# Earlier input loads and statistics in the opening slots, and attention tiles rescheduled around the first and last batches

A Trainium2 kernel in raw Bass, reviewed for correctness before it was run.

## The reference

~~~python
import numpy as np
import jax
import jax.numpy as jnp
def _softmax(x, axis=-1):
    return jax.nn.softmax(x, axis=axis)
def _gelu(x):
    return jax.nn.gelu(x, approximate=True)
def _silu(x):
    return jax.nn.silu(x)
def _sigmoid(x):
    return jax.nn.sigmoid(x)
def _layernorm(x, axis=-1, eps=1e-5):
    m = jnp.mean(x, axis=axis, keepdims=True)
    v = jnp.var(x, axis=axis, keepdims=True)
    return (x - m) / jnp.sqrt(v + eps)
def _scatter_add(tgt, idx, src, axis=0):
    return tgt.at[idx].add(src)
def _segment_sum(src, seg, n):
    return jax.ops.segment_sum(src, seg, n)
kernel_name = 'mk_adj_preln_d1_adj_1024_567e30'
def setup_inputs(seed: int = 0):
    np.random.seed(seed)
    _w = jnp.asarray
    def _rec_inputs():
        import jax
        import jax.numpy as jnp
        _gk = jax.random.key(seed)
        x = -0.0003929 + 0.9999 * jax.random.normal(jax.random.fold_in(_gk, 1), (32, 512, 1024), jnp.float32)
        _a = jax.random.bernoulli(jax.random.fold_in(_gk, 2), 0.0625, (512, 512))
        _a = jnp.logical_or(_a, jnp.swapaxes(_a, -1, -2))
        _a = jnp.logical_or(_a, jnp.eye(512, dtype=bool))
        _af = _a.astype(jnp.float32)
        _af = _af * jax.random.uniform(jax.random.fold_in(_gk, 3), (512, 512), jnp.float32, 0.05, 0.198159)
        adj = _af
        return x, adj
    x, adj = _rec_inputs()
    def _L0_gnn_setup():
        import jax, jax.numpy as jnp
        import numpy as np
        NEG_SLOPE = 0.01
        key = jax.random.key(seed)
        k1, k2, k3, k4, k5 = jax.random.split(key, 5)
        B, C, N, O = (32, 512, 1024, 512)
        x = jax.random.normal(k1, (B, C, N), dtype=jnp.float32)
        wq = jax.random.normal(k2, (C,), dtype=jnp.float32) * (1.0 / np.sqrt(C))
        wk = jax.random.normal(k3, (C,), dtype=jnp.float32) * (1.0 / np.sqrt(C))
        wm = jax.random.normal(k4, (O, C), dtype=jnp.float32) * (1.0 / np.sqrt(C))
        bm = jax.random.normal(k5, (O,), dtype=jnp.float32) * 0.01
        return {'x': x, 'wq': wq, 'wk': wk, 'wm': wm, 'bm': bm}
    _L0_gnn_all = _L0_gnn_setup()
    _L0_gnn_in = {k: v for k, v in _L0_gnn_all.items() if k in ('wq', 'wk', 'bm', )}
    del _L0_gnn_all
    return {
        "x": x,
        "adj": adj,
        "L0_gnn_wq": _L0_gnn_in["wq"],
        "L0_gnn_wk": _L0_gnn_in["wk"],
        "L0_gnn_bm": _L0_gnn_in["bm"],
    }
def reference(x, adj, L0_gnn_wq, L0_gnn_wk, L0_gnn_bm):
    import jax
    import jax.numpy as jnp
    def _L0_gnn_ref(x, wq, wk, wm, bm):
        import jax, jax.numpy as jnp
        import numpy as np
        NEG_SLOPE = 0.01
        q = jnp.einsum('c,bcn->bn', wq, x)
        k = jnp.einsum('c,bcn->bn', wk, x)
        scores = q[:, None, :] + k[:, :, None]
        scores = jnp.where(scores > 0, scores, NEG_SLOPE * scores)
        att = jax.nn.softmax(scores, axis=-1)
        agg = jnp.einsum('bcn,bmn->bcm', x, att)
        out = jnp.einsum('oc,bcm->bom', wm, agg) + bm[None, :, None]
        return jax.nn.relu(out)
    h = jnp.maximum(_layernorm(x, axis=-1), 0.0)
    x = x + _L0_gnn_ref(h, L0_gnn_wq, L0_gnn_wk, adj, L0_gnn_bm)
    return x
_drawn_inputs = setup_inputs
def setup_inputs(seed=0):
    import zlib
    import numpy as np
    out = dict(_drawn_inputs(seed))
    spreads = {}
    factors = {'L0_gnn_wq': 8.0, 'L0_gnn_wk': 8.0, 'L0_gnn_bm': 8.0}
    for name, (base, spread) in spreads.items():
        noise = np.random.default_rng([zlib.crc32(name.encode()), seed]).standard_normal(out[name].shape)
        drawn = base * np.exp(spread * noise) if base else spread * noise
        out[name] = jnp.asarray(drawn.astype(out[name].dtype))
    for name, factor in factors.items():
        out[name] = (out[name] * factor).astype(out[name].dtype)
    return out
~~~

## The kernel before

This version passed the check below.

~~~python
import concourse.bass as bass
from concourse import mybir
from contextlib import ExitStack
def preln_graph_attention_kernel(
    nc: bass.Bass,
    x: bass.AP,
    adj: bass.AP,
    wq: bass.AP,
    wk: bass.AP,
    bm: bass.AP,
    out: bass.AP,
):
    f32, f16, bf16, u32 = mybir.dt.float32, mybir.dt.float16, mybir.dt.bfloat16, mybir.dt.uint32
    ALU = mybir.AluOpType
    ACT = mybir.ActivationFunctionType
    AX = mybir.AxisListType
    NB, C, N = x.shape
    O = adj.shape[0]
    P = 128
    CT, OT, NT = C // P, O // P, N // P
    MH = 512
    HALVES = N // MH
    GROUPS = HALVES * OT
    XS = 3
    OB = 4
    WC = O + 2
    WB = WC // 2
    EPS = 1e-5
    SLOPE = 0.01
    ATT_SCALE = 2.0 ** 15
    Z_CAP = 80.0
    MIN_SCALE = 2.0 ** -120
    EXPONENT_BITS = 0x7F800000
    q_dram = nc.dram_tensor("q_row", [N], f32).ap()
    ab_dram = nc.dram_tensor("ab_rows", [2, N], f32).ap()
    ctx = ExitStack()
    with ctx:
        def sb(name, shape, dt):
            return ctx.enter_context(nc.sbuf_tensor(name, shape, dt))
        def sem(name):
            return ctx.enter_context(nc.semaphore(name))
        x_sb = sb("x_sb", [P, XS, CT, N], f32)
        h_sb = sb("h_sb", [P, 2, CT, N], f16)
        y_sb = sb("y_sb", [P, 2, 2, NT, WC], f16)
        att_sb = sb("att_sb", [P, 2, 2, NT, N], f16)
        w_sb = sb("w_sb", [P, 2, CT, WC], f16)
        rows = sb("rows", [P, 2, N], f32)
        xn = sb("xn", [P, 2, N], f32)
        att_a = sb("att_a", [P, 2, N], f32)
        att_f = sb("att_f", [P, 2, N], f32)
        unused = sb("unused", [P, 2, N], bf16)
        stats = sb("stats", [P, CT, 2, 6], f32)
        mean_var = sb("mean_var", [P, CT, 2], f32)
        var_eps = sb("var_eps", [P, CT], f32)
        minus_half = sb("minus_half", [P, CT], f32)
        minus_one = sb("minus_one", [P, CT], f32)
        three_halves = sb("three_halves", [P, CT], f32)
        eps = sb("eps", [P, CT], f32)
        rs0 = sb("rs0", [P, CT], f32)
        rs1 = sb("rs1", [P, CT], f32)
        rs2 = sb("rs2", [P, CT], f32)
        rs3 = sb("rs3", [P, CT], f32)
        rstd = sb("rstd", [P, CT], f32)
        shift = sb("shift", [P, CT], f32)
        qk_col = sb("qk_col", [P, 2, 2, NT], f32)
        qmax = sb("qmax", [P, 3], f32)
        z_col = sb("z_col", [P, 2, NT], f32)
        r_col = sb("r_col", [P, NT], f32)
        e_col = sb("e_col", [P, 2, NT], f32)
        den = sb("den", [P, NT], f32)
        rden = sb("rden", [P, NT], f32)
        ab_col = sb("ab_col", [P, 2, NT], f32)
        bias = sb("bias", [P, OT], f32)
        out_scale = sb("out_scale", [P, OT], f32)
        qk_scale = sb("qk_scale", [P, 2], f32)
        prep = att_sb[:, 0, :, :, :].rearrange("p a t m -> p (a t m)").bitcast(f32)
        adj_f = prep[:, 0:OT * C].rearrange("p (o c) -> p o c", o=OT)
        adj_s = prep[:, OT * C:2 * OT * C].rearrange("p (o c) -> p o c", o=OT)
        qk_all = prep[:, 2 * OT * C:2 * OT * C + 2 * C].rearrange("p (j c) -> p j c", j=2)
        at = 2 * OT * C + 2 * C
        ident = prep[:, at:at + P]
        qk_w = prep[:, at + P:at + P + 2 * CT].rearrange("p (j c) -> p j c", j=2)
        qk_ws = prep[:, at + P + 8:at + P + 8 + 2 * CT].rearrange("p (j c) -> p j c", j=2)
        amax = prep[:, at + P + 16:at + P + 22]
        amax_g = prep[:, at + P + 24:at + P + 30]
        pow2 = prep[:, at + P + 32:at + P + 38]
        inv2 = prep[:, at + P + 40:at + P + 46]
        h_one = att_sb[:, 1, :, 0:CT, :]
        psY = ctx.enter_context(nc.psum_tensor("psY", [P, 2, 2, 512], f32))
        psO = ctx.enter_context(nc.psum_tensor("psO", [P, OB, MH], f32))
        x_loaded = [[sem(f"x_loaded{o}_{p}") for p in range(2)] for o in range(CT)]
        x_stored = [sem(f"x_stored{o}") for o in range(OT)]
        s_adj = [sem(f"adj_loaded{o}") for o in range(OT)]
        s_w = sem("vectors_loaded")
        s_prep = sem("prep_step")
        s_ident = sem("ident_ready")
        s_const = sem("const_ready")
        s_wT = sem("adj_transposed")
        s_whi = sem("w_hi_ready")
        s_w_ready = sem("w_ready")
        s_stats = sem("stats_ready")
        s_mv = sem("mean_var_ready")
        s_rs = sem("rstd_step")
        s_rstd = sem("rstd_ready")
        s_xn = sem("xn_ready")
        s_hhi = sem("h_hi_ready")
        s_h = sem("h_ready")
        s_ydone = sem("y_done")
        s_yhi = sem("y_hi_ready")
        s_y = sem("y_ready")
        s_qk = sem("qk_ready")
        s_qout = sem("q_in_dram")
        s_qbc = sem("q_spread")
        s_qmax = sem("qmax_step")
        s_z = sem("z_step")
        s_e = sem("e_ready")
        s_den = sem("den_ready")
        s_rden = sem("rden_ready")
        s_ab = sem("ab_ready")
        s_about = sem("ab_in_dram")
        s_abbc = sem("ab_spread")
        s_a = sem("att_a_ready")
        s_af = sem("att_f_ready")
        s_ahi = sem("att_hi_ready")
        s_att = sem("att_ready")
        s_odone = sem("out_done")
        s_relu = sem("relu_ready")
        s_added = sem("residual_added")
        block = ctx.enter_context(nc.Block())
        def slots(eng, slot):
            for s in (-1, 0, 1):
                slot(s, s % 2)
            with eng.Fori(0, (NB - 4) // 2) as i:
                for par in range(2):
                    slot(eng.snap(2 * i + (2 + par)), par)
            for s in (NB - 2, NB - 1):
                slot(s, s % 2)
        def ahead(s):
            return NB - 1 - s if isinstance(s, int) else 2
        def is_slot(s, *which):
            return isinstance(s, int) and s in which
        def tiles_before(b):
            return 0 if is_slot(b, 0, 1) else NT // 2
        def x_tile(b, o, lo=0, hi=N):
            if isinstance(b, int):
                return x_sb[:, b % XS, o, lo:hi]
            return x_sb[:, bass.ds(b, 1), o, lo:hi]
        def x_slot(eng, b):
            return b if isinstance(b, int) else eng.snap(b % XS)
        def h_of(b):
            return h_one if is_slot(b, 1) else h_sb
        def flat(b, ap):
            return ap if isinstance(b, int) else ap.rearrange("p (a n) -> p a n", a=1)
        @block.sync
        def _(sp):
            for o in range(OT):
                sp.dma_start(adj_f[:, o, :], adj[o * P:(o + 1) * P, :]).then_inc(s_adj[o], 16)
            def load_x(b, par, stored):
                xs = x_slot(sp, b)
                for o in range(CT):
                    if not is_slot(b, 0, 1, 2):
                        sp.wait_ge(x_stored[o], stored)
                    src = x[b, o * P:(o + 1) * P, :] if isinstance(b, int) else \
                        x[bass.ds(b, 1), o * P:(o + 1) * P, :].rearrange("b p n -> p b n")
                    sp.dma_start(x_tile(xs, o), src).then_inc(x_loaded[o][par], 16)
            load_x(0, 0, 0)
            load_x(1, 1, 0)
            def slot(s, par):
                xs = None if is_slot(s, -1) else x_slot(sp, s)
                if ahead(s) >= 2 and not is_slot(s, -1):
                    load_x(s + 2, par, s * 16)
                if ahead(s) >= 1:
                    sp.wait_ge(s_qk, s + 2)
                    sp.dma_start(q_dram.rearrange("(p t) -> p t", t=NT), qk_col[:, 1 - par, 0, :]).then_inc(s_qout, 16)
                    if not is_slot(s, -1):
                        sp.wait_ge(s_att, (s + 1) * NT)
                        sp.nop(nofuse=True)
                    sp.wait_ge(s_qout, (s + 2) * 16)
                    sp.dma_start(rows[:, 0, :], q_dram.rearrange("(a n) -> a n", a=1).broadcast_to([P, N]))\
                      .then_inc(s_qbc, 16)
                    sp.wait_ge(s_ab, s + 2)
                    sp.dma_start(ab_dram.rearrange("j (p t) -> p j t", t=NT), ab_col[:, :, :]).then_inc(s_about, 16)
                    sp.wait_ge(s_about, (s + 2) * 16)
                    sp.dma_start(rows[:, :, :],
                                 ab_dram.rearrange("(a j) n -> a j n", a=1).broadcast_to([P, 2, N]))\
                      .then_inc(s_abbc, 16)
                if not is_slot(s, -1):
                    for o in range(OT):
                        sp.wait_ge(s_added, s * GROUPS + (CT + GROUPS - OT + o + 1))
                        dst = out[s, o * P:(o + 1) * P, :] if isinstance(s, int) else \
                            out[bass.ds(s, 1), o * P:(o + 1) * P, :].rearrange("b p n -> p b n")
                        sp.dma_start(dst, x_tile(xs, o)).then_inc(x_stored[o], 16)
            slots(sp, slot)
            for o in range(OT):
                sp.wait_ge(x_stored[o], 16 * NB)
        @block.gpsimd
        def _(pool):
            nc.gpsimd.memset(ident, 0.0).then_inc(s_ident, 1)
            nc.gpsimd.memset(minus_half[:, :], -0.5)
            nc.gpsimd.memset(minus_one[:, :], -1.0)
            nc.gpsimd.memset(three_halves[:, :], 1.5)
            nc.gpsimd.memset(eps[:, :], EPS).then_inc(s_const, 1)
            pool.wait_ge(s_ident, 1)
            nc.gpsimd.affine_select(out=ident, in_=ident, compare_op=ALU.not_equal, fill=1.0, base=0,
                                    pattern=[[-1, P]], channel_multiplier=1).then_inc(s_ident, 1)
            pool.wait_ge(s_const, 1)
            def inverse_root(b):
                STEPS = 8
                pool.wait_ge(s_mv, b + 1)
                nc.gpsimd.tensor_tensor(var_eps[:, :], mean_var[:, :, 1], eps[:, :], ALU.add).then_inc(s_rs, 1)
                pool.wait_ge(s_rs, b * STEPS + 1)
                nc.gpsimd.tensor_tensor(rs0[:, :], var_eps[:, :], minus_half[:, :], ALU.pow).then_inc(s_rs, 1)
                pool.wait_ge(s_rs, b * STEPS + 2)
                nc.gpsimd.tensor_tensor(rs1[:, :], var_eps[:, :], rs0[:, :], ALU.mult).then_inc(s_rs, 1)
                pool.wait_ge(s_rs, b * STEPS + 3)
                nc.gpsimd.tensor_tensor(rs2[:, :], rs1[:, :], rs0[:, :], ALU.mult).then_inc(s_rs, 1)
                pool.wait_ge(s_rs, b * STEPS + 4)
                nc.gpsimd.tensor_tensor(rs3[:, :], rs2[:, :], minus_half[:, :], ALU.mult).then_inc(s_rs, 1)
                pool.wait_ge(s_rs, b * STEPS + 5)
                nc.gpsimd.tensor_tensor(rs1[:, :], rs3[:, :], three_halves[:, :], ALU.add).then_inc(s_rs, 1)
                pool.wait_ge(s_rs, b * STEPS + 6)
                nc.gpsimd.tensor_tensor(rstd[:, :], rs1[:, :], rs0[:, :], ALU.mult).then_inc(s_rs, 1)
                pool.wait_ge(s_rs, b * STEPS + 7)
                nc.gpsimd.tensor_tensor(rs3[:, :], mean_var[:, :, 0], rstd[:, :], ALU.mult).then_inc(s_rs, 1)
                pool.wait_ge(s_rs, b * STEPS + 8)
                nc.gpsimd.tensor_tensor(shift[:, :], rs3[:, :], minus_one[:, :], ALU.mult).then_inc(s_rstd, 1)
            inverse_root(0)
            def slot(s, par):
                if ahead(s) >= 2:
                    inverse_root(s + 2)
            slots(pool, slot)
        @block.scalar
        def _(act):
            for j, w in enumerate((wq, wk)):
                act.dma_start(qk_all[:, j, :], w.rearrange("(a c) -> a c", a=1).broadcast_to([P, C])).then_inc(s_w, 16)
            for j, w in enumerate((wq, wk)):
                act.dma_start(qk_w[:, j, :], w.rearrange("(t p) -> p t", p=P), allow_slow_non_contiguous=True)\
                   .then_inc(s_w, 16)
            act.dma_start(bias[:, :], bm.rearrange("(t p) -> p t", p=P), allow_slow_non_contiguous=True)\
               .then_inc(s_w, 16)
            for c in range(CT):
                act.wait_ge(s_wT, CT)
                nc.scalar.activation(w_sb[:, 0, c, 0:O], psO[:, c, :], ACT.Copy).then_inc(s_whi, 1)
            def h_hi(b, o, xs):
                if o == 0:
                    act.wait_ge(s_rstd, b + 1)
                if not is_slot(b, 0, 1):
                    act.wait_ge(s_h, b * CT + (o - 1))
                    nc.scalar.activation(flat(b, xn[:, o % 2, :]), x_tile(xs, o), ACT.Identity,
                                         bias=shift[:, o:o + 1], scale=rstd[:, o:o + 1]).then_inc(s_xn, 1)
                nc.scalar.activation(flat(b, h_of(b)[:, 0, o, :]), x_tile(xs, o), ACT.Relu,
                                     bias=shift[:, o:o + 1], scale=rstd[:, o:o + 1]).then_inc(s_hhi, 1)
            def exps(b, par):
                q = qk_col[:, par, 0, :]
                act.wait_ge(s_z, b * 2 + 2)
                nc.scalar.activation(rows[:, 1, :], rows[:, 0, :], ACT.Exp, bias=qmax[:, 2:3], scale=SLOPE)
                nc.scalar.activation(r_col[:, :], z_col[:, 1, :], ACT.Exp)
                nc.scalar.activation(rows[:, 0, :], rows[:, 0, :], ACT.Exp, bias=qmax[:, 1:2]).then_inc(s_e, 1)
                nc.scalar.activation(e_col[:, 0, :], q, ACT.Exp, bias=qmax[:, 1:2])
                nc.scalar.activation(e_col[:, 1, :], q, ACT.Exp, bias=qmax[:, 2:3], scale=SLOPE).then_inc(s_e, 1)
            def att_a_part(b, par, t):
                if t == 0:
                    act.wait_ge(s_e, b * 2 + 2)
                    act.wait_ge(s_abbc, b * 16 + 16)
                if not (is_slot(b, 0) and t < 2):
                    act.wait_ge(s_af, b * NT + (t - 1))
                nc.scalar.activation(att_a[:, t % 2, :], rows[:, 0, :], ACT.Copy,
                                     scale=e_col[:, 0, t:t + 1]).then_inc(s_a, 1)
            def att_hi(b, par, t):
                act.wait_ge(s_af, b * NT + (t + 1))
                nc.scalar.activation(att_sb[:, par, 0, t, :], att_f[:, t % 2, :], ACT.Copy).then_inc(s_ahi, 1)
            def att_steps(b, par, lo, hi):
                for t in range(lo, hi, 2):
                    for step in (att_a_part, att_hi):
                        for u in (t, t + 1):
                            step(b, par, u)
                            yield
            def y_hi(b, par, t):
                act.wait_ge(s_ydone, b * NT + (t + 1))
                nc.scalar.activation(y_sb[:, par, 0, t, :].rearrange("p (j c) -> p j c", j=2),
                                     psY[:, t % 2, :, 0:WB], ACT.Copy).then_inc(s_yhi, 1)
            def relu(s, g):
                act.wait_ge(s_odone, s * GROUPS + (g + 1))
                nc.scalar.activation(psO[:, g % OB, :], psO[:, g % OB, :], ACT.Relu,
                                     bias=bias[:, g % OT:g % OT + 1],
                                     scale=out_scale[:, g % OT:g % OT + 1]).then_inc(s_relu, 1)
            for o in range(CT):
                h_hi(0, o, 0)
            def slot(s, par):
                if is_slot(s, -1):
                    for t in range(NT):
                        y_hi(0, 0, t)
                        if t >= 4:
                            h_hi(1, t - 4, 1)
                    return
                steps = att_steps(s, par, tiles_before(s), NT)
                for t in range(NT if ahead(s) >= 1 else 0):
                    if is_slot(s, 0) and t == 2:
                        exps(0, 0)
                    if not is_slot(s, 0):
                        next(steps, None)
                        if tiles_before(s) == 0:
                            next(steps, None)
                    y_hi(s + 1, 1 - par, t)
                for _ in steps:
                    pass
                xs = x_slot(act, s + 2) if ahead(s) >= 2 else None
                relu(s, 0)
                if is_slot(s, 0):
                    for g in (1, 2, 3):
                        relu(s, g)
                    for o in range(CT):
                        h_hi(2, o, xs)
                    relu(s, 4)
                    exps(1, 1)
                else:
                    if ahead(s) >= 1:
                        exps(s + 1, 1 - par)
                    relu(s, 1)
                    if ahead(s) >= 2:
                        h_hi(s + 2, 0, xs)
                        h_hi(s + 2, 1, xs)
                    relu(s, 2)
                    if ahead(s) >= 2:
                        h_hi(s + 2, 2, xs)
                        h_hi(s + 2, 3, xs)
                    relu(s, 3)
                    relu(s, 4)
                if ahead(s) >= 1:
                    steps = att_steps(s + 1, 1 - par, 0, tiles_before(s + 1))
                    for _ in range(4):
                        next(steps, None)
                    relu(s, 5)
                    for _ in steps:
                        pass
                else:
                    relu(s, 5)
                relu(s, 6)
                relu(s, 7)
            slots(act, slot)
        @block.vector
        def _(dve):
            def layer_stats(b, par, o, xs):
                dve.wait_ge(x_loaded[o][par], b * 8 + (16 - 8 * par))
                for j in range(2):
                    step = nc.vector.bn_stats(stats[:, o, j, :], x_tile(xs, o, j * 512, (j + 1) * 512))
                if o < CT - 1:
                    return
                step.then_inc(s_stats, 1)
                dve.wait_ge(s_stats, b + 1)
                dve.nop(nofuse=True)
                for o in range(CT):
                    step = nc.vector.bn_aggr(mean_var[:, o, :], stats[:, o, :, :].rearrange("p a b -> p (a b)"))
                step.then_inc(s_mv, 1)
            def layer_norm(b, o):
                if o == 0:
                    dve.wait_ge(s_rstd, b + 1)
                if not (b == 0 and o < 2):
                    dve.wait_ge(s_h, b * CT + (o - 1))
                nc.vector.tensor_scalar(xn[:, o % 2, :], x_tile(b, o), mean_var[:, o, 0:1], rstd[:, o:o + 1],
                                        ALU.subtract, ALU.mult).then_inc(s_xn, 1)
            def h_lo(b, o):
                dve.wait_ge(s_xn, b * CT + (o + 1))
                dve.wait_ge(s_hhi, b * CT + (o + 1))
                nc.vector.scalar_tensor_tensor(h_of(b)[:, 1, o, :], xn[:, o % 2, :], 0.0,
                                               h_of(b)[:, 0, o, :], ALU.max, ALU.subtract).then_inc(s_h, 1)
            for o in range(OT):
                dve.wait_ge(s_adj[o], 16)
                nc.vector.reduce_max(amax[:, o:o + 1], adj_f[:, o, :], AX.X, apply_absolute_value=True)
            dve.wait_ge(s_w, 16 * 5)
            for j in range(2):
                step = nc.vector.reduce_max(amax[:, OT + j:OT + j + 1], qk_all[:, j, :], AX.X,
                                            apply_absolute_value=True)
            step.then_inc(s_prep, 1)
            dve.wait_ge(s_prep, 1)
            nc.vector.tensor_scalar(amax_g, amax, MIN_SCALE, None, ALU.max).then_inc(s_prep, 1)
            dve.wait_ge(s_prep, 2)
            nc.vector.tensor_scalar(pow2.bitcast(u32), amax_g.bitcast(u32), EXPONENT_BITS, None,
                                    ALU.bitwise_and).then_inc(s_prep, 1)
            dve.wait_ge(s_prep, 3)
            nc.vector.reciprocal(inv2, pow2).then_inc(s_prep, 1)
            nc.vector.tensor_scalar(out_scale[:, :], pow2[:, 0:OT], 1.0 / ATT_SCALE, None, ALU.mult)
            nc.vector.tensor_copy(qk_scale[:, :], pow2[:, OT:OT + 2])
            dve.wait_ge(s_prep, 4)
            for o in range(OT):
                nc.vector.tensor_scalar(adj_s[:, o, :], adj_f[:, o, :], inv2[:, o:o + 1], None, ALU.mult)
            for j in range(2):
                step = nc.vector.tensor_scalar(qk_ws[:, j, :], qk_w[:, j, :], inv2[:, OT + j:OT + j + 1], None,
                                               ALU.mult)
            step.then_inc(s_prep, 1)
            dve.wait_ge(s_prep, 5)
            w_vec = [w_sb[:, i, :, O:WC].rearrange("p c j -> p j c") for i in range(2)]
            nc.vector.tensor_copy(w_vec[0], qk_ws).then_inc(s_prep, 1)
            layer_stats(0, 0, 0, 0)
            dve.wait_ge(s_prep, 6)
            nc.vector.tensor_tensor(w_vec[1], qk_ws, w_vec[0], ALU.subtract)
            for o in range(1, CT):
                layer_stats(0, 0, o, 0)
            for c in range(CT):
                dve.wait_ge(s_whi, c + 1)
                nc.vector.tensor_tensor(w_sb[:, 1, c, 0:O], psO[:, c, :], w_sb[:, 0, c, 0:O], ALU.subtract)\
                  .then_inc(s_added, 1)
            for o in (0, 2):
                for step in (layer_norm, h_lo):
                    step(0, o)
                    step(0, o + 1)
            def y_lo(b, par, t):
                dve.wait_ge(s_yhi, b * NT + (t + 1))
                step = nc.vector.tensor_tensor(qk_col[:, par, :, t], psY[:, t % 2, 1, WB - 2:WB], qk_scale[:, :],
                                               ALU.mult)
                if t == NT - 1:
                    step.then_inc(s_qk, 1)
                nc.vector.tensor_tensor(y_sb[:, par, 1, t, :].rearrange("p (j c) -> p j c", j=2),
                                        psY[:, t % 2, :, 0:WB],
                                        y_sb[:, par, 0, t, :].rearrange("p (j c) -> p j c", j=2),
                                        ALU.subtract).then_inc(s_y, 1)
            def q_max(b, par):
                dve.wait_ge(s_qbc, b * 16 + 16)
                nc.vector.reduce_max(qmax[:, 0:1], rows[:, 0, :], AX.X).then_inc(s_qmax, 1)
                dve.wait_ge(s_qmax, b + 1)
                nc.vector.tensor_scalar(z_col[:, 0, :], qk_col[:, par, 1, :], qmax[:, 0:1], 1.0 - SLOPE,
                                        ALU.add, ALU.mult).then_inc(s_z, 1)
                nc.vector.tensor_scalar(qmax[:, 1:2], qmax[:, 0:1], -1.0, None, ALU.mult)
                nc.vector.tensor_scalar(qmax[:, 2:3], qmax[:, 0:1], -SLOPE, None, ALU.mult)
                dve.wait_ge(s_z, b * 2 + 1)
                nc.vector.tensor_scalar(z_col[:, 1, :], z_col[:, 0, :], Z_CAP, None, ALU.min).then_inc(s_z, 1)
            def denominator(b, t):
                if t == 0:
                    dve.wait_ge(s_e, b * 2 + 1)
                if not (is_slot(b, 0) and t < 2):
                    dve.wait_ge(s_den, b * NT + (t - 1))
                nc.vector.scalar_tensor_tensor(unused[:, t % 2, :], rows[:, 0, :], r_col[:, t:t + 1],
                                               rows[:, 1, :], ALU.mult, ALU.max,
                                               accum_out=den[:, t:t + 1]).then_inc(s_den, 1)
            def a_and_b(b):
                dve.wait_ge(s_den, b * NT + NT)
                nc.vector.reciprocal(rden[:, :], den[:, :]).then_inc(s_rden, 1)
                dve.wait_ge(s_rden, b + 1)
                nc.vector.tensor_scalar(ab_col[:, 1, :], rden[:, :], ATT_SCALE, None, ALU.mult)
                nc.vector.scalar_tensor_tensor(ab_col[:, 0, :], rden[:, :], ATT_SCALE, r_col[:, :],
                                               ALU.mult, ALU.mult).then_inc(s_ab, 1)
            def att_sum(b, par, t):
                if t == 0:
                    dve.wait_ge(s_e, b * 2 + 2)
                dve.wait_ge(s_a, b * NT + (t + 1))
                if not (is_slot(b, 0) and t < 2):
                    dve.wait_ge(s_att, b * NT + (t - 1))
                nc.vector.scalar_tensor_tensor(att_f[:, t % 2, :], rows[:, 1, :], e_col[:, 1, t:t + 1],
                                               att_a[:, t % 2, :], ALU.mult, ALU.max).then_inc(s_af, 1)
            def att_lo(b, par, t):
                dve.wait_ge(s_ahi, b * NT + (t + 1))
                nc.vector.tensor_tensor(att_sb[:, par, 1, t, :], att_f[:, t % 2, :],
                                        att_sb[:, par, 0, t, :], ALU.subtract).then_inc(s_att, 1)
            def att_steps(b, par, lo, hi):
                for t in range(lo, hi, 2):
                    for step in (att_sum, att_lo):
                        for u in (t, t + 1):
                            step(b, par, u)
                            yield
            def add(s, g, xs):
                half, o = divmod(g, OT)
                dve.wait_ge(s_relu, s * GROUPS + (g + 1))
                xt = x_tile(xs, o, half * MH, (half + 1) * MH)
                nc.vector.tensor_tensor(xt, flat(s, psO[:, g % OB, :]), xt, ALU.add).then_inc(s_added, 1)
            def slot(s, par):
                if is_slot(s, -1):
                    for t in range(NT):
                        y_lo(0, 0, t)
                        if t < CT:
                            layer_stats(1, 1, t, 1)
                        elif t < CT + 2:
                            o = (t - CT) * 2
                            for step in (layer_norm, h_lo):
                                step(1, o)
                                step(1, o + 1)
                    return
                steps = att_steps(s, par, tiles_before(s), NT)
                for t in range(NT if ahead(s) >= 1 else 0):
                    if is_slot(s, 0):
                        if t == 1:
                            q_max(0, 0)
                        if 3 <= t < 7:
                            denominator(0, 2 * (t - 3))
                            denominator(0, 2 * (t - 3) + 1)
                        if t == 7:
                            a_and_b(0)
                    else:
                        next(steps, None)
                        if tiles_before(s) == 0:
                            next(steps, None)
                    y_lo(s + 1, 1 - par, t)
                for _ in steps:
                    pass
                xs = x_slot(dve, s)
                if ahead(s) >= 2:
                    xs2 = x_slot(dve, s + 2)
                    for o in range(CT):
                        layer_stats(s + 2, par, o, xs2)
                if is_slot(s, 0):
                    for g in range(4):
                        add(s, g, xs)
                    for o in range(CT):
                        h_lo(2, o)
                    q_max(1, 1)
                    add(s, 4, xs)
                    for t in range(NT):
                        denominator(1, t)
                    a_and_b(1)
                    for g in range(5, GROUPS):
                        add(s, g, xs)
                    return
                if ahead(s) >= 1:
                    q_max(s + 1, 1 - par)
                add(s, 0, xs)
                if ahead(s) >= 1:
                    for t in range(NT // 2):
                        denominator(s + 1, t)
                add(s, 1, xs)
                if ahead(s) >= 1:
                    for t in range(NT // 2, NT):
                        denominator(s + 1, t)
                    a_and_b(s + 1)
                add(s, 2, xs)
                if ahead(s) >= 2:
                    h_lo(s + 2, 0)
                    h_lo(s + 2, 1)
                add(s, 3, xs)
                if ahead(s) >= 2:
                    h_lo(s + 2, 2)
                    h_lo(s + 2, 3)
                if ahead(s) >= 1:
                    steps = att_steps(s + 1, 1 - par, 0, tiles_before(s + 1))
                    for g in (4, 5):
                        for _ in range(4):
                            next(steps, None)
                        add(s, g, xs)
                else:
                    add(s, 4, xs)
                    add(s, 5, xs)
                add(s, 6, xs)
                add(s, 7, xs)
            slots(dve, slot)
        @block.tensor
        def _(pe):
            pe.wait_ge(s_ident, 2)
            pe.wait_ge(s_prep, 5)
            for c in range(CT):
                for o in range(OT):
                    step = nc.tensor.transpose(psO[:, c, o * P:(o + 1) * P], adj_s[:, o, c * P:(c + 1) * P], ident)
                step.then_inc(s_wT, 1)
            pe.wait_ge(s_added, CT)
            def y_gemm(b, par):
                for t in range(NT):
                    if not (is_slot(b, 0) and t < 2):
                        pe.wait_ge(s_y, b * NT + (t - 1))
                    for c in range(CT):
                        if t == 0:
                            pe.wait_ge(s_h, b * CT + (c + 1))
                        for n, (hp, wp) in enumerate(((0, 0), (0, 1), (1, 0))):
                            for j in range(2):
                                step = nc.tensor.matmul(psY[:, t % 2, j, 0:WB], h_of(b)[:, hp, c, t:N:NT],
                                                        w_sb[:, wp, c, j * WB:(j + 1) * WB],
                                                        start=(c == 0 and n == 0), stop=(c == CT - 1 and n == 2))
                    step.then_inc(s_ydone, 1)
            def out_part(s, par, g, t):
                half, o = divmod(g, OT)
                if t == 0:
                    pe.wait_ge(s_added, s * GROUPS + (g + 1))
                if g == 0:
                    pe.wait_ge(s_y, s * NT + (t + 1))
                    pe.wait_ge(s_att, s * NT + (t + 1))
                for n, (yp, ap) in enumerate(((0, 0), (0, 1), (1, 0))):
                    step = nc.tensor.matmul(psO[:, g % OB, :], y_sb[:, par, yp, t, o * P:(o + 1) * P],
                                            att_sb[:, par, ap, t, half * MH:(half + 1) * MH],
                                            start=(t == 0 and n == 0), stop=(t == NT - 1 and n == 2))
                if t == NT - 1:
                    step.then_inc(s_odone, 1)
            def out_gemm(s, par):
                if tiles_before(s) == 0:
                    for t in range(NT):
                        for g in range(OT):
                            out_part(s, par, g, t)
                for g in range(OT if tiles_before(s) == 0 else 0, GROUPS):
                    for t in range(NT):
                        out_part(s, par, g, t)
            def slot(s, par):
                if ahead(s) >= 1:
                    y_gemm(s + 1, 1 - par)
                if not is_slot(s, -1):
                    out_gemm(s, par)
            slots(pe, slot)
_INS = ['x', 'adj', 'L0_gnn_wq', 'L0_gnn_wk', 'L0_gnn_bm']
def kernel(**inputs):
    import numpy as _np
    import concourse.bacc as _bacc
    from concourse import mybir as _mybir
    from concourse.bass_utils import run_bass_kernel_spmd as _run
    nc = _bacc.Bacc("TRN2", target_bir_lowering=False, num_devices=1)
    arrays, args = {}, []
    for name in _INS:
        a = _np.ascontiguousarray(inputs[name])
        arrays[f"in_{name}_dram"] = a
        args.append(nc.dram_tensor(f"in_{name}_dram", a.shape, _mybir.dt.from_np(a.dtype), kind="ExternalInput").ap())
    shape = _np.shape(inputs['x'])
    args.append(nc.dram_tensor("out_0_dram", shape, _mybir.dt.float32, kind="ExternalOutput").ap())
    preln_graph_attention_kernel(nc, *args)
    r = _run(nc, [arrays], core_ids=[0])
    return r.results[0]["out_0_dram"]
~~~

## The change

The change shortens the pipeline's ramp-up and drain. It fetches the third batch into the free third `x_sb` slot during the prologue, and moves its layer statistics ahead of batch 0's attention tiles. It spreads batch 1's normalisation more evenly over slot -1 and starts batch 1's attention steps two y tiles later in slot 1. In slot 30 it builds all eight attention tiles of the last batch, so slot 31 can go straight to the output matmuls.

~~~diff
--- before.py
+++ after.py
@@ -139,9 +139,13 @@
             return NB - 1 - s if isinstance(s, int) else 2
         def is_slot(s, *which):
             return isinstance(s, int) and s in which
         def tiles_before(b):
-            return 0 if is_slot(b, 0, 1) else NT // 2
+            return 0 if is_slot(b, 0, 1) else NT if is_slot(b, NB - 1) else NT // 2
+        def steps_before_y(s, t):
+            if tiles_before(s) > 0:
+                return 1
+            return 0 if is_slot(s, 0) or t < 2 else 3
         def x_tile(b, o, lo=0, hi=N):
             if isinstance(b, int):
                 return x_sb[:, b % XS, o, lo:hi]
             return x_sb[:, bass.ds(b, 1), o, lo:hi]
@@ -157,18 +161,19 @@
                 sp.dma_start(adj_f[:, o, :], adj[o * P:(o + 1) * P, :]).then_inc(s_adj[o], 16)
             def load_x(b, par, stored):
                 xs = x_slot(sp, b)
                 for o in range(CT):
-                    if not is_slot(b, 0, 1, 2):
+                    if not is_slot(b, *range(XS)):
                         sp.wait_ge(x_stored[o], stored)
                     src = x[b, o * P:(o + 1) * P, :] if isinstance(b, int) else \
                         x[bass.ds(b, 1), o * P:(o + 1) * P, :].rearrange("b p n -> p b n")
                     sp.dma_start(x_tile(xs, o), src).then_inc(x_loaded[o][par], 16)
             load_x(0, 0, 0)
             load_x(1, 1, 0)
+            load_x(2, 0, 0)
             def slot(s, par):
                 xs = None if is_slot(s, -1) else x_slot(sp, s)
-                if ahead(s) >= 2 and not is_slot(s, -1):
+                if ahead(s) >= 2 and not is_slot(s, -1, 0):
                     load_x(s + 2, par, s * 16)
                 if ahead(s) >= 1:
                     sp.wait_ge(s_qk, s + 2)
                     sp.dma_start(q_dram.rearrange("(p t) -> p t", t=NT), qk_col[:, 1 - par, 0, :]).then_inc(s_qout, 16)
@@ -289,19 +294,17 @@
             def slot(s, par):
                 if is_slot(s, -1):
                     for t in range(NT):
                         y_hi(0, 0, t)
-                        if t >= 4:
-                            h_hi(1, t - 4, 1)
+                        if 2 <= t < 2 + CT:
+                            h_hi(1, t - 2, 1)
                     return
                 steps = att_steps(s, par, tiles_before(s), NT)
                 for t in range(NT if ahead(s) >= 1 else 0):
                     if is_slot(s, 0) and t == 2:
                         exps(0, 0)
-                    if not is_slot(s, 0):
+                    for _ in range(steps_before_y(s, t)):
                         next(steps, None)
-                        if tiles_before(s) == 0:
-                            next(steps, None)
                     y_hi(s + 1, 1 - par, t)
                 for _ in steps:
                     pass
                 xs = x_slot(act, s + 2) if ahead(s) >= 2 else None
@@ -465,15 +468,15 @@
             def slot(s, par):
                 if is_slot(s, -1):
                     for t in range(NT):
                         y_lo(0, 0, t)
-                        if t < CT:
-                            layer_stats(1, 1, t, 1)
-                        elif t < CT + 2:
-                            o = (t - CT) * 2
-                            for step in (layer_norm, h_lo):
-                                step(1, o)
-                                step(1, o + 1)
+                        if t < 2:
+                            layer_stats(1, 1, 2 * t, 1)
+                            layer_stats(1, 1, 2 * t + 1, 1)
+                        elif t < 6:
+                            step = (layer_norm, h_lo)[t % 2]
+                            for o in range(2):
+                                step(1, (t - 2) // 2 * 2 + o)
                     return
                 steps = att_steps(s, par, tiles_before(s), NT)
                 for t in range(NT if ahead(s) >= 1 else 0):
                     if is_slot(s, 0):
@@ -483,17 +486,18 @@
                             denominator(0, 2 * (t - 3))
                             denominator(0, 2 * (t - 3) + 1)
                         if t == 7:
                             a_and_b(0)
-                    else:
+                    for _ in range(steps_before_y(s, t)):
                         next(steps, None)
-                        if tiles_before(s) == 0:
-                            next(steps, None)
                     y_lo(s + 1, 1 - par, t)
+                if is_slot(s, 0):
+                    for o in range(CT):
+                        layer_stats(2, 0, o, 2)
                 for _ in steps:
                     pass
                 xs = x_slot(dve, s)
-                if ahead(s) >= 2:
+                if ahead(s) >= 2 and not is_slot(s, 0):
                     xs2 = x_slot(dve, s + 2)
                     for o in range(CT):
                         layer_stats(s + 2, par, o, xs2)
                 if is_slot(s, 0):
@@ -533,8 +537,10 @@
                     for g in (4, 5):
                         for _ in range(4):
                             next(steps, None)
                         add(s, g, xs)
+                    for _ in steps:
+                        pass
                 else:
                     add(s, 4, xs)
                     add(s, 5, xs)
                 add(s, 6, xs)
~~~

## The check

The check is the build for the chip, then a run in the instruction-level simulator with its race detector on. The run must end, and the outputs must be finite and agree with the reference within bounds. The ways it can end:

A. it passes
B. a data race: two accesses to the same memory (SBUF, PSUM or DRAM) that nothing orders, a PSUM bank conflict among them
C. a semaphore race: a wait that different increments can meet, or an increment or clear that is not ordered with a wait and can change what the wait sees
D. deadlock or hang: instructions wait on each other for ever, whether the build finds the cycle, the simulator stops, or the run times out
E. NaN or inf turns up in an output or on the way
F. wrong values: finite, but they differ from the reference by more than the check allows
G. a read of memory that was never written or still holds another tile's data, or an access out of bounds
H. the build refuses the kernel: no space, an operand or instruction that the hardware rules do not allow, or a check of the builder such as low-precision accumulation
I. the chip stops the program with an error

## The review, before the run

**Input loads: the least trusted place.** The prologue now issues `load_x(0, 0, 0)`, `load_x(1, 1, 0)` and `load_x(2, 0, 0)` back to back on the sync queue. `if not is_slot(b, *range(XS))` skips the only wait for all three.

The destinations are disjoint: `x_sb` slots 0, 1 and 2. The semaphores are not. Batches 0 and 2 both have `par` 0, so each `x_loaded[o][0]` receives `.then_inc(x_loaded[o][par], 16)` from two DMAs that nothing separates.

The consumer is `dve.wait_ge(x_loaded[o][par], b * 8 + (16 - 8 * par))`. For b=0 it waits for 16, for b=2 it waits for 32, and for b=1 it waits for 16 on the other semaphore. The wait for 32 is sound because it needs both transfers.

The wait for 16 is not. The DMA page of the Trainium skill states that a transfer's 16 counts come from engines that finish independently, and that two DMAs in flight on one semaphore can meet a threshold meant for the first. For example, 12 counts from batch 0 plus 4 from batch 2 let `bn_stats` read `x_sb[:, 0, o, :]` before it has fully landed. Issue order on one queue does not close this.

Before the change, batch 2's load was issued in sync slot 0. That came after slot -1's `sp.wait_ge(s_qk, s + 2)`, hence after y(0), hence after DVE had passed every wait for 16. The two parity semaphores relied on that order. Later loads keep it: `load_x(s + 2, ...)` follows the previous slot's `s_qk` wait, so batch s's load has already been consumed.

**Early statistics for batch 2.** `layer_stats(2, 0, o, 2)` now runs before att(0).
- It overwrites `mean_var` and lets Pool overwrite `rstd` and `shift`.
- Their batch 1 readers are Pool's `inverse_root(1)`, DVE's `layer_norm(1, ...)` and ACT's `h_hi(1, ...)`.
- DVE has passed y_lo(1,7), which implies y_gemm(1), all of `s_h` for batch 1 and all of `s_hhi` for batch 1. This is safe.

**Slot -1.**
- DVE does the statistics at t=0,1, layer_norm 0,1 at t=2, h_lo 0,1 at t=3, layer_norm 2,3 at t=4 and h_lo 2,3 at t=5. ACT does h_hi(1, t-2) at t=2..5.
- h_lo(1,1) needs ACT's t=3, behind y_hi(0,3). That needs PE tile 3, which needs `s_y` >= 2, already met at t=1.
- h_lo(1,3) needs y_hi(0,5), which needs `s_y` >= 4, also met. layer_norm(1,2) waits for `s_h` >= 5, raised at t=3. There is no cycle.

**Slot 1.** `steps_before_y` gives 0 for t<2 and then 3, so 18 calls cover 16 steps on both ACT and DVE. At t=3 ACT does hi1, a2, a3 and DVE does lo1, sum2, sum3, so each wait is on an earlier or concurrent step. The y tiles need only y_lo two tiles back. `h_one` is overwritten only after y_gemm(1) is complete.

**Slots 30 and 31.**
- `tiles_before(31)` is 8. ACT and DVE each run 16 steps for batch 31 in slot 30, with the rest drained before relu/add 6. The range in slot 31 is 8..8, which is empty.
- `s_a`, `s_af`, `s_ahi` and `s_att` still rise by 8 for the batch.
- `att_sb` parity 1 was last read by out_gemm(29), and `relu(30, 4)` proves that finished. PE reads parity 0 meanwhile.
- out_gemm(30) depends on adds 0..3 of its own slot for banks 4..7, so the longer tile run between relu 5 and relu 6 blocks nobody. `rows` and `e_col` have no later writer.
- In ordinary slots DVE's new final drain finds eight steps already consumed.

**Stores.** The slot 1 load of batch 3 still waits for `x_stored` >= 16. The final wait is a full total.

**Shapes, numerics, build.** No operand shape, dtype, allocation or arithmetic changes, and `x_tile(2, ...)` lies within `XS`=3.

The remaining suspicion is the shared `x_loaded[o][0]`. A race detector should report it as a threshold that either load can meet.

Chances: A 12%, B 6%, C 77%, D 2%, E 0.5%, F 1%, G 1%, H 0.3%, I 0.2%.

Forecast: C.

## The result

The version failed with a semaphore race.

~~~text
SemaphoreRace: DVE (I-1287) waits for semaphore $100 x_loaded0_0 >= 16, which can be met by SP (I-56) (incremented it to 16) and also by SP (I-64) (incremented it to 32): on hardware the wait may pass after either.
~~~

## The repair

A later version passed the same check. Against the failing version:

~~~diff
--- before.py
+++ after.py
@@ -169,6 +169,7 @@
                     sp.dma_start(x_tile(xs, o), src).then_inc(x_loaded[o][par], 16)
             load_x(0, 0, 0)
             load_x(1, 1, 0)
+            sp.wait_ge(s_mv, 1)
             load_x(2, 0, 0)
             def slot(s, par):
                 xs = None if is_slot(s, -1) else x_slot(sp, s)
~~~

## Why

**The semaphore.** The failing version adds `load_x(2, 0, 0)` directly after `load_x(0, 0, 0)` and `load_x(1, 1, 0)`. Each load ends in `.then_inc(x_loaded[o][par], 16)`. Batches 0 and 2 both carry `par` 0, so for each `o` they raise the same semaphore, `x_loaded[o][0]`. No wait on the sync queue stands between them, because `if not is_slot(b, *range(XS))` leaves out the `x_stored` wait for batches 0, 1 and 2.

**The waiter.** DVE waits in `layer_stats` with `dve.wait_ge(x_loaded[o][par], b * 8 + (16 - 8 * par))`.
- For b=0, par=0 the threshold is 0 + 16 = 16.
- For b=2, par=0 it is 16 + 16 = 32.
- Batch 1 also waits for 16, but on `x_loaded[o][1]`.

So a wait of 16 on `x_loaded0_0` is batch 0's, at `o` = 0.

**The message.** It names I-56, which takes the semaphore to 16, and I-64, which takes it to 32. The difference of 8 fits the code: four DMAs of batch 0 and four of batch 1 come before batch 2's first. The two `o` = 0 transfers can be in flight together, and DVE need not have passed its wait when the second is issued. The threshold can therefore be met by either, or by a mixture of both. Batch 2's wait for 32 has no such doubt, since it needs both full increments.

**Why the earlier version passed.** It issued batch 2's load in sync slot 0. Slot -1 comes first in that queue and holds `sp.wait_ge(s_qk, s + 2)`, which is 1 there. `s_qk` reaches 1 only after y of batch 0, hence after DVE has passed batch 0's load waits. Moving the load up took it out from behind that wait.

**The repair.** It adds one line, `sp.wait_ge(s_mv, 1)`, before `load_x(2, 0, 0)`. In `layer_stats`, `step.then_inc(s_mv, 1)` sits on the last `bn_aggr`. On DVE that follows the waits for `o` = 0, 1, 2 and 3 of the same batch. Once `s_mv` is 1, all four waits for 16 have passed, and only then can batch 2 add its 16. One wait thus covers all four semaphores.

This is a cure and not a way to quiet the tool, because it restores the order the shared counter needs. It adds no cycle: batch 0's statistics need loads already issued, and nothing that sits behind the new wait on the sync queue. The repaired version passed the check.

**Lines with no part in it.** The repair leaves `tiles_before`, `steps_before_y`, the new slot -1 order, the early `layer_stats(2, 0, o, 2)` and the extra drains as they were, and the version passes. The `range(XS)` spelling skips the same batches as `0, 1, 2` did.

**Not settled.** The tool printed one semaphore. That `x_loaded[1..3][0]` had the same fault follows from the loop over `o`, not from a message. Separate semaphores for the three `x_sb` slots might also work (not run), but the loop body covers two parities and picks its semaphores in Python, so that would need a reworked loop as well as recounted thresholds. No timing is shown, so what the early load still gains is unknown.

## On a chip

Yes, it could do harm: the DMA page of the Trainium skill states that two DMAs in flight on one semaphore can let a wait pass before the first has fully landed, and reports partitions seen stale that way on trn2. Here `bn_stats` for batch 0 could read parts of `x_sb` that have not arrived and give wrong statistics. This rests on that page and the code; no chip run is shown.

## The review in hindsight

The review named the cause and the right letter. The deciding step was to set aside the disjoint buffers, "The destinations are disjoint: `x_sb` slots 0, 1 and 2. The semaphores are not.", and then compute both thresholds, 16 and 32, from the wait expression. It also found what had ordered the loads before: slot -1's `s_qk` wait. It checked that the later loads still stand behind such a wait.

One loose phrase lies outside the fault. The review speaks of "adds 0..3 of its own slot for banks 4..7". `psO` has four banks (`OB = 4`), indexed 0 to 3 by `g % OB`, and it is groups 4..7 that use them again; where `psO` lies in PSUM is not shown. The conclusion drawn there, that nothing is blocked, does not depend on it.

## What to carry to other kernels

When a load is moved earlier, check its completion semaphore as well as its buffer: a free slot in a three-deep buffer is not enough by itself if the semaphores alternate over two and the wait for the earlier load on the same semaphore may not have passed when the new one is issued. For each semaphore, list the DMAs that can be in flight on it at once, and ask whether the wait for the first has passed before the second is issued. Find which wait the moved instruction used to stand behind. If that wait was the order, put back one that proves the consumer has passed, as `sp.wait_ge(s_mv, 1)` does here.
